# A change to a kernel

A Trainium2 kernel in Tile for eight cores. Each change is traced through the code before it is run; then its result is given, and at the end why.

## The inputs

From the reference program:

~~~python
kernel_name = 'mk_early_fusion_d1_tok_img768_r4_a2e494'
~~~

The reference program's inputs, by name, type and shape, before any split over the cores:

~~~text
x: bfloat16 [64, 1, 96, 96]
txt: bfloat16 [64, 128, 192]
L0_tok_W: bfloat16 [192, 256]
L0_attn_ln_g: bfloat16 [192]
L0_attn_ln_b: bfloat16 [192]
L0_attn_W_qkv: bfloat16 [192, 576]
L0_attn_b_qkv: bfloat16 [576]
L0_attn_qn_g: bfloat16 [16]
L0_attn_qn_b: bfloat16 [16]
L0_attn_kn_g: bfloat16 [16]
L0_attn_kn_b: bfloat16 [16]
L0_attn_W_proj: bfloat16 [192, 192]
L0_attn_b_proj: bfloat16 [192]
L0_ffn_gumbel_weights: bfloat16 [3]
L0_ffn_n1l_g: bfloat16 [192]
L0_ffn_n1l_b: bfloat16 [192]
L0_ffn_n1s_g: bfloat16 [192]
L0_ffn_n1s_b: bfloat16 [192]
L0_ffn_w_qkv: bfloat16 [192, 576]
L0_ffn_w_proj: bfloat16 [192, 192]
L0_ffn_b_proj: bfloat16 [192]
L0_ffn_n2l_g: bfloat16 [192]
L0_ffn_n2l_b: bfloat16 [192]
L0_ffn_n2s_g: bfloat16 [192]
L0_ffn_n2s_b: bfloat16 [192]
L0_ffn_w_fc1: bfloat16 [192, 768]
L0_ffn_b_fc1: bfloat16 [768]
L0_ffn_w_fc2: bfloat16 [768, 192]
L0_ffn_b_fc2: bfloat16 [192]
~~~

## The kernel

This version passes the check below.

~~~python
from concourse import act_sets, bass, mybir
from concourse.masks import make_identity
F32 = mybir.dt.float32
BF = mybir.dt.bfloat16
ACTF = mybir.ActivationFunctionType
ALU = mybir.AluOpType
AX = mybir.AxisListType
EPS = 1e-5
STAGGER = 7
PREP_AT = 8
MLP_LAG = 0
LN_EXP_SET = [a.name for a in act_sets.SETS].index("natural_log_exp_and_others")
VEC = ["attn_ln_g", "attn_ln_b", "ffn_n1s_g", "ffn_n1s_b", "ffn_n1l_g", "ffn_n1l_b",
       "ffn_n2s_g", "ffn_n2s_b", "ffn_n2l_g", "ffn_n2l_b"]
VI = {n: i for i, n in enumerate(VEC)}
def input_shard_spec():
    return {}
def kernel(tc, ins, outs):
    nc = tc.nc
    W = lambda n: ins["L0_" + n]
    out_d = outs[0]
    pid = nc.sync.partition_id()
    import contextlib
    es = contextlib.ExitStack()
    with es:
        cp = es.enter_context(tc.sbuf_pool(name="const", bufs=1))
        wp = es.enter_context(tc.sbuf_pool(name="work", bufs=2))
        pS = es.enter_context(tc.psum_pool(name="ps", bufs=2))
        pQ = es.enter_context(tc.psum_pool(name="pq", bufs=2))
        pM = es.enter_context(tc.psum_pool(name="pm", bufs=2))
        dp = es.enter_context(tc.tile_pool(name="dram", bufs=2, space=bass.MemoryType.DRAM))
        def c(shape, dt, name):
            return cp.tile(shape, dt, name=name)
        def ps_s(dt=F32):
            return pS.tile([128, 2, 512], dt, name="s", tag="s")
        def ps_o():
            return pM.tile([128, 512], F32, name="o", tag="m")
        def ps_q(shape, dt=F32):
            return pQ.tile(shape, dt, name="q", tag="q")
        def ps_m(shape, dt=F32):
            return pM.tile(shape, dt, name="m", tag="m")
        nc.scalar.add_instruction(mybir.InstLoadActFuncSet(
            name=nc.get_next_instruction_name(), engine=mybir.EngineType.Activation, act_func_set_id=LN_EXP_SET))
        xim = [c([128, 24, 96], BF, f"xim{i}") for i in range(2)]
        txt = [c([128, 2, 192], BF, f"txt{p}") for p in range(4)]
        h0s = [c([128, 192], F32, f"h0_{p}") for p in range(4)]
        for t in h0s:
            nc.vector.memset(t[:], 0.0)
        def load_img(i):
            src = ins["x"][bass.ds(pid * 4 + (32 if i == 0 else 0), 4)].rearrange(
                "b c (nh i) w -> i (b c nh) w", i=16)
            for jj in range(8):
                nc.sync.dma_start(out=xim[i][16 * jj:16 * jj + 16, :, 0:89], in_=src[:, :, jj:jj + 89])
        def load_txt(p):
            off = 32 + 2 * p if p < 2 else 2 * (p - 2)
            src = ins["txt"][bass.ds(pid * 4 + off, 2)].rearrange("b t c -> t b c")
            nc.sync.dma_start(out=txt[p][:], in_=src)
        wt_raw = c([128, 2, 256], BF, "wt_raw")
        nc.scalar.dma_start(out=wt_raw[:, 0], in_=W("tok_W")[0:128, :])
        nc.scalar.dma_start(out=wt_raw[0:64, 1], in_=W("tok_W")[128:192, :])
        load_txt(0)
        load_img(0)
        vrow = c([16, 192], BF, "vrow")
        for n in VEC[:2]:
            nc.scalar.dma_start(out=vrow[VI[n]:VI[n] + 1, :], in_=W(n)[:].unsqueeze(0))
        wq1_raw = c([128, 2, 576], BF, "wq1_raw")
        nc.scalar.dma_start(out=wq1_raw[:, 0], in_=W("attn_W_qkv")[0:128, :])
        nc.scalar.dma_start(out=wq1_raw[0:64, 1], in_=W("attn_W_qkv")[128:192, :])
        brow = c([65, 576], BF, "brow")
        nc.scalar.dma_start(out=brow[64:65, :], in_=W("attn_b_qkv")[:].unsqueeze(0))
        qkg = c([16, 3], BF, "qkg")
        for i, n in enumerate(["attn_qn_g", "attn_qn_b", "attn_kn_g"]):
            nc.sync.dma_start(out=qkg[:, i:i + 1], in_=W(n)[:].unsqueeze(1))
        for n in VEC[2:]:
            nc.sync.dma_start(out=vrow[VI[n]:VI[n] + 1, :], in_=W(n)[:].unsqueeze(0))
        load_txt(1)
        ident = c([128, 128], BF, "ident")
        make_identity(nc, ident[:])
        wp1_raw = c([65, 3, 192], BF, "wp1_raw")
        nc.vector.memset(wp1_raw[64:65, 1:3, :], 0.0)
        nc.gpsimd.dma_start(out=wp1_raw[64:65, 0, :], in_=W("attn_b_proj")[:].unsqueeze(0))
        nc.gpsimd.dma_start(out=wp1_raw[0:64], in_=W("attn_W_proj")[:, :].rearrange("(j p) c -> p j c", p=64))
        wq2_raw = c([128, 2, 576], BF, "wq2_raw")
        nc.gpsimd.dma_start(out=wq2_raw[:, 0], in_=W("ffn_w_qkv")[0:128, :])
        nc.gpsimd.dma_start(out=wq2_raw[0:64, 1], in_=W("ffn_w_qkv")[128:192, :])
        gum = c([128, 3], BF, "gum")
        nc.gpsimd.dma_start(out=gum[:], in_=W("ffn_gumbel_weights")[:].partition_broadcast(128))
        biasr = c([1, 192], BF, "biasr")
        nc.sync.dma_start(out=biasr[:], in_=W("ffn_b_fc2")[:].unsqueeze(0))
        load_img(1)
        load_txt(2)
        load_txt(3)
        wp2_raw = c([65, 3, 192], BF, "wp2_raw")
        nc.vector.memset(wp2_raw[64:65, 1:3, :], 0.0)
        nc.sync.dma_start(out=wp2_raw[64:65, 0, :], in_=W("ffn_b_proj")[:].unsqueeze(0))
        nc.sync.dma_start(out=wp2_raw[0:64], in_=W("ffn_w_proj")[:, :].rearrange("(j p) c -> p j c", p=64))
        w1_raw = c([128, 2, 768], BF, "w1_raw")
        nc.sync.dma_start(out=w1_raw[:, 0], in_=W("ffn_w_fc1")[0:128, :])
        nc.sync.dma_start(out=w1_raw[0:64, 1], in_=W("ffn_w_fc1")[128:192, :])
        w2_raw = c([128, 6, 192], BF, "w2_raw")
        nc.sync.dma_start(out=w2_raw[:], in_=W("ffn_w_fc2")[:, :].rearrange("(k p) c -> p k c", p=128))
        b1row = c([6, 128], BF, "b1row")
        nc.sync.dma_start(out=b1row[:], in_=W("ffn_b_fc1")[:].rearrange("(k p) -> k p", p=128))
        epsb = c([128, 1], F32, "epsb")
        nc.vector.memset(epsb[:], EPS)
        ones = c([1, 128], BF, "ones")
        nc.vector.memset(ones[:], 1.0)
        qh = [c([128, 24, 32], BF, f"qh{i}") for i in range(4)]
        for t in qh:
            nc.vector.memset(t[:], 0.0)
        Vt = [c([128, 3, 12, 32], BF, f"V{p}") for p in range(4)]
        for t in Vt:
            nc.vector.memset(t[:, :, :, 16:32], 0.0)
            nc.vector.memset(t[:, :, 0, 16:17], 1.0)
        OH = c([128, 6, 32], BF, "OH")
        nc.gpsimd.memset(OH[:], 0.0)
        nc.gpsimd.memset(OH[:, 0, 6:32], 1.0)
        for r in range(6):
            nc.gpsimd.memset(OH[:, r, r:r + 1], 1.0)
        OHT = c([128, 3, 32], BF, "OHT")
        nc.gpsimd.memset(OHT[:], 0.0)
        for j in range(3):
            nc.gpsimd.memset(OHT[0:36, j, j:j + 1], 1.0)
            nc.gpsimd.memset(OHT[64:100, j, j + 3:j + 4], 1.0)
        perm = c([65, 128], BF, "perm")
        nc.vector.memset(perm[:], 0.0)
        nc.vector.tensor_copy(perm[0:64].rearrange("p (g d) -> p g d", g=4)[:, :, 0:16],
                              ident[0:64, 0:64].rearrange("p (g d) -> p g d", g=4))
        nc.vector.memset(perm[64:65, 16:17], 1.0)
        rep = c([16, 128], BF, "rep")
        nc.vector.memset(rep[:], 0.0)
        for g in range(4):
            nc.vector.tensor_copy(rep[:, 32 * g:32 * g + 16], ident[0:16, 0:16])
        osb = [c([128, 3, 192], BF, f"osb{p}") for p in range(4)]
        for t in osb:
            nc.gpsimd.memset(t[:, 2, :], 0.0)
        wT = c([128, 2, 192], BF, "wT")
        wt_p = c([128, 2, 256], BF, "wt_p")
        for z, n in ((0, 128), (1, 64)):
            for k in range(2):
                nc.vector.tensor_copy(wt_p[0:n, z, 128 * k:128 * k + 128].rearrange("o (j i) -> o j i", j=8),
                                      wt_raw[0:n, z, :].rearrange("o (i k j) -> o k j i", k=2, j=8)[:, k])
        for k in range(2):
            t = ps_m([128, 192], BF)
            nc.tensor.transpose(t[:, 0:128], wt_p[:, 0, 128 * k:128 * k + 128], ident[:])
            nc.tensor.transpose(t[:, 128:192], wt_p[0:64, 1, 128 * k:128 * k + 128], ident[0:64, 0:64])
            nc.vector.tensor_copy(wT[:, k, :], t[:])
        vcol = c([128, 2, 10], BF, "vcol")
        def vec_cols(n0, n1):
            t = ps_m([128, 2, 16], BF)
            n = n1
            nc.tensor.transpose(t[:, 0, 0:n], vrow[0:n, 0:128], ident[0:n, 0:n])
            nc.tensor.transpose(t[0:64, 1, 0:n], vrow[0:n, 128:192], ident[0:n, 0:n])
            nc.vector.tensor_copy(vcol[:, 0, n0:n1], t[:, 0, n0:n1])
            nc.vector.tensor_copy(vcol[0:64, 1, n0:n1], t[0:64, 1, n0:n1])
        vec_cols(0, 2)
        WA = c([128, 2, 576], BF, "WA")
        def center(dst, src, rows, nm):
            r0, r1 = rows
            mean = wp.tile([128, 24], F32, name="cmean", tag="cmean")
            sv = src[r0:r1, 0:384].rearrange("p (h d) -> p h d", d=16)
            nc.vector.tensor_reduce(mean[r0:r1, :], sv, axis=AX.X, op=ALU.add)
            nc.vector.tensor_scalar(mean[r0:r1, :], mean[r0:r1, :], 1.0 / 16, None, op0=ALU.mult)
            nc.vector.tensor_tensor(
                dst[r0:r1, 0:384].rearrange("p (h d) -> p h d", d=16), sv,
                mean[r0:r1, :].unsqueeze(2).to_broadcast([r1 - r0, 24, 16]), ALU.subtract)
            nc.vector.tensor_copy(dst[r0:r1, 384:576], src[r0:r1, 384:576])
        for k, kk in ((0, 128), (1, 64)):
            wg = wp.tile([128, 576], F32, name="wg", tag="wg", bufs=1)
            nc.vector.tensor_scalar(wg[0:kk, :], wq1_raw[0:kk, k, :], vcol[0:kk, k, 0:1], None, op0=ALU.mult)
            center(WA[:, k, :], wg, (0, kk), f"w{k}")
        bps = ps_s()
        for n0, n1, b in ((0, 512, 0), (512, 576, 1)):
            nc.tensor.matmul(bps[64:65, b, 0:n1 - n0], lhsT=vcol[:, 0, 1:2], rhs=wq1_raw[:, 0, n0:n1], start=True, stop=False)
            nc.tensor.matmul(bps[64:65, b, 0:n1 - n0], lhsT=vcol[0:64, 1, 1:2], rhs=wq1_raw[0:64, 1, n0:n1], start=False, stop=True)
        bsum = c([65, 576], F32, "bsum")
        nc.vector.tensor_tensor(bsum[64:65, 0:512], bps[64:65, 0, :], brow[64:65, 0:512], ALU.add)
        nc.vector.tensor_tensor(bsum[64:65, 512:576], bps[64:65, 1, 0:64], brow[64:65, 512:576], ALU.add)
        center(WA[:, 1, :], bsum, (64, 65), "b")
        qk_ps = ps_m([128, 4])
        nc.tensor.matmul(qk_ps[:, 0:3], lhsT=rep[:], rhs=qkg[:], start=True, stop=True)
        qaff = c([128, 5], F32, "qaff")
        nc.vector.tensor_copy(qaff[:, 0:3], qk_ps[:, 0:3])
        nc.vector.tensor_scalar(qaff[:, 3:5], qaff[:, 0:2], qaff[:, 2:3], 0.25, op0=ALU.mult, op1=ALU.mult)
        def proj_w(raw, dst):
            t = ps_s()
            nc.tensor.matmul(t[:, 0, 0:384], lhsT=perm[:], rhs=raw[:, 0:2, :].rearrange("p j c -> p (j c)"), start=True, stop=True)
            nc.tensor.matmul(t[:, 1, 0:192], lhsT=perm[:], rhs=raw[:, 2, :], start=True, stop=True)
            nc.scalar.copy(dst[:, 0:2, :].rearrange("p j c -> p (j c)"), t[:, 0, 0:384])
            nc.scalar.copy(dst[:, 2, :], t[:, 1, 0:192])
        Wp1 = c([128, 3, 192], BF, "Wp1")
        xh_i = [0]
        lnb = c([128, 2], F32, "lnb")
        nc.vector.memset(lnb[:, 0:1], EPS * EPS)
        nc.vector.memset(lnb[:, 1:2], EPS)
        def rstd_of(mv, double, nm):
            l = wp.tile([128, 3], F32, name="l" + nm, tag="l" + nm)
            r = wp.tile([128, 3], F32, name="r" + nm, tag="r" + nm, bufs=4)
            i = 0 if double else 1
            nc.scalar.activation(l[:], mv[:, :, 1], ACTF.Ln, bias=lnb[:, i:i + 1], scale=(1.0 + EPS) if double else 1.0)
            nc.scalar.activation(r[:], l[:], ACTF.Exp, scale=-0.5)
            return r
        def layernorm(srcs, xT, x2, double):
            mv = wp.tile([128, 3, 2], F32, name="mv", tag="mv", bufs=4)
            st = wp.tile([128, 3, 6], F32, name="st", tag="st", bufs=4)
            for t in range(3):
                nc.vector.bn_stats(st[:, t, :], srcs[t])
            for t in range(3):
                nc.vector.bn_aggr(mv[:, t, :], st[:, t, :])
            nm = wp.tile([128, 3], F32, name="nm", tag="nm", bufs=4)
            nc.vector.tensor_scalar(nm[:], mv[:, :, 0], -1.0, None, op0=ALU.mult)
            rs = rstd_of(mv, double, "s")
            if x2 is not None:
                rs1 = rstd_of(mv, False, "s1")
            yield
            x = wp.tile([128, 3, 256], BF, name="xh", tag="xh", bufs=3)
            nc.gpsimd.memset(x[:, :, 193:256], 0.0)
            nc.gpsimd.memset(x[:, :, 192:193], 1.0)
            for t in range(3):
                nc.gpsimd.tensor_scalar(x[:, t, 0:192], srcs[t], nm[:, t:t + 1], rs[:, t:t + 1], op0=ALU.add, op1=ALU.mult)
            yield
            if x2 is not None:
                for t in range(3):
                    nc.gpsimd.tensor_scalar(x2[:, t, :], srcs[t], nm[:, t:t + 1], rs1[:, t:t + 1], op0=ALU.add, op1=ALU.mult)
            for t in range(3):
                tp = ps_m([128, 2, 128], BF)
                for k in range(2):
                    nc.tensor.transpose(tp[:, k, :], x[:, t, k * 128:(k + 1) * 128], ident[:])
                nc.vector.tensor_copy(xT[:, :, t * 128:(t + 1) * 128], tp[:])
            yield
        qh_i = [0]
        def new_xT():
            return wp.tile([128, 2, 384], BF, name="xT", tag="xT", bufs=4)
        def stage_A(p, st):
            hp = ps_m([128, 192])
            h0 = h0s[p]
            for a in range(2):
                b0 = (2 * (p % 2) + a) * 6
                for k in range(2):
                    c0 = b0 * 96 + 8 * k
                    lw = xim[p // 2].rearrange("p n w -> p (n w)")[:, c0:c0 + 561:16]
                    nc.tensor.matmul(hp[64 * a:64 * a + 36, :], lhsT=lw, rhs=wT[:, k, :], start=(k == 0), stop=(k == 1))
                nc.vector.tensor_copy(h0[64 * a:64 * a + 36, :], hp[64 * a:64 * a + 36, :])
            yield
            srcs = [txt[p][:, 0, :], txt[p][:, 1, :], h0[:, :]]
            xT = new_xT()
            yield from layernorm(srcs, xT, None, True)
            ssq = wp.tile([128, 3, 24], F32, name="ssq", tag="ssq", bufs=4)
            lnv = wp.tile([128, 3, 24], F32, name="lnv", tag="lnv", bufs=4)
            rst = wp.tile([128, 3, 24], F32, name="rst", tag="rst", bufs=4)
            qT = wp.tile([128, 3, 328], BF, name="qT", tag="qT", bufs=3)
            kT = wp.tile([128, 3, 328], BF, name="kT", tag="kT", bufs=3)
            for t in range(3):
                yield "acq"
                qk = ps_q([128, 384])
                for k, kk in ((0, 128), (1, 65)):
                    nc.tensor.matmul(qk[:], lhsT=xT[0:kk, k, t * 128:(t + 1) * 128], rhs=WA[0:kk, k, 0:384], start=(k == 0), stop=(k == 1))
                qkv = qk.rearrange("p (h d) -> p h d", d=16)
                sq = wp.tile([128, 24, 16], BF, name="sq", tag="sq")
                nc.scalar.activation(sq[:], qkv, ACTF.Square)
                nc.vector.tensor_reduce(ssq[:, t, :], sq[:], axis=AX.X, op=ALU.add)
                value(p, xT, WA[:, :, 384:576], t)
                yield
                nc.scalar.activation(lnv[:, t, :], ssq[:, t, :], ACTF.Ln, bias=epsb[:], scale=1.0 / 16)
                nc.scalar.activation(rst[:, t, :], lnv[:, t, :], ACTF.Exp, scale=-0.5)
                yield
                q_ = qh[qh_i[0] % 4]
                qh_i[0] += 1
                nc.vector.tensor_tensor(q_[:, :, 0:16], qkv, rst[:, t, :].unsqueeze(2).to_broadcast([128, 24, 16]), ALU.mult)
                yield "rel"
                tp = ps_m([128, 6, 128], BF)
                for i in range(6):
                    nc.tensor.transpose(tp[:, i, :], q_[:, 4 * i:4 * i + 4, :].rearrange("p h d -> p (h d)"), ident[:])
                if t < 2:
                    qd, kd = qT[:, :, 164 * t:164 * t + 128], kT[:, :, 164 * t:164 * t + 128]
                    qs, ks = tp[:, 0:3, :], tp[:, 3:6, :]
                else:
                    qd, kd = [z.rearrange("p j (a n) -> p j a n", a=2)[:, :, :, 128:164] for z in (qT, kT)]
                    qs, ks = [tp[:, 3 * z:3 * z + 3, :].rearrange("p j (a n) -> p j a n", a=2)[:, :, :, 0:36] for z in range(2)]
                nc.vector.tensor_scalar(qd, qs, qaff[:, 3:4], qaff[:, 4:5], op0=ALU.mult, op1=ALU.add)
                nc.scalar.copy(kd, ks)
                yield
            st.update(srcs=srcs, qT=qT, kT=kT)
        def value(p, xT, w, t):
            vp = ps_m([128, 192])
            for k, kk in ((0, 128), (1, 65)):
                nc.tensor.matmul(vp[:], lhsT=xT[0:kk, k, t * 128:(t + 1) * 128], rhs=w[0:kk, k, :], start=(k == 0), stop=(k == 1))
            nc.vector.tensor_copy(Vt[p][:, t, :, 0:16], vp.rearrange("p (h d) -> p h d", d=16))
        def attention(p, st):
            qT, kT = st["qT"], st["kT"]
            big = wp.tile([128, 6, 2, 328], BF, name="big", tag="big", bufs=4)
            bigf = big.rearrange("p k i n -> p (k i n)").rearrange("p (a g n) -> p a g n", a=2, g=4)
            Pm = [bigf[:, 0], bigf[:, 1]]
            for a in range(2):
                P = Pm[a]
                for u in range(2):
                    s = ps_s()
                    for j in range(3):
                        for gg in range(2):
                            g = 2 * u + gg
                            nc.tensor.matmul(s[:, gg, j * 164:(j + 1) * 164],
                                             lhsT=kT[32 * g:32 * g + 16, j, 164 * a:164 * a + 128],
                                             rhs=qT[32 * g:32 * g + 16, j, 164 * a:164 * a + 164],
                                             start=(j == 0), stop=(j == 2), skip_group_check=True)
                    nc.scalar.activation(P[:, 2 * u:2 * u + 2, :], s[:, :, 0:492], ACTF.Exp)
                    yield
            Pt = wp.tile([128, 4, 492], BF, name="Pt", tag="Pt", bufs=3)
            for u in range(2):
                s = ps_s()
                for j in range(3):
                    for a in range(2):
                        m = 64 if a == 0 else 36
                        for gg in range(2):
                            g = 2 * u + gg
                            nc.tensor.matmul(s[64 * a:64 * a + m, gg, j * 164:(j + 1) * 164],
                                             lhsT=kT[32 * g:32 * g + 16, j, 164 * a + 128:164 * a + 128 + m],
                                             rhs=qT[32 * g:32 * g + 16, j, 164 * a:164 * a + 164],
                                             start=(j == 0), stop=(j == 2), skip_group_check=True)
                nc.scalar.activation(Pt[0:100, 2 * u:2 * u + 2, :], s[0:100, :, 0:492], ACTF.Exp)
                yield
            D = ps_o()
            for r in range(6):
                a, j = divmod(r, 3)
                for g in range(4):
                    nc.tensor.matmul(D[32 * g:32 * g + 32, 0:164], lhsT=OH[:, r, :], rhs=Pm[a][:, g, j * 164:(j + 1) * 164],
                                     start=(r == 0), stop=False, skip_group_check=True, tile_position=(0, 32 * g))
            for j in range(3):
                for g in range(4):
                    nc.tensor.matmul(D[32 * g:32 * g + 32, 0:164], lhsT=OHT[0:100, j, :], rhs=Pt[0:100, g, j * 164:(j + 1) * 164],
                                     start=False, stop=(j == 2), skip_group_check=True, tile_position=(0, 32 * g))
            ld = wp.tile([128, 164], F32, name="ld", tag="ld", bufs=3)
            rd = wp.tile([128, 164], BF, name="rd", tag="rd", bufs=3)
            nc.scalar.activation(ld[:], D[:, 0:164], ACTF.Ln)
            nc.scalar.activation(rd[:], ld[:], ACTF.Exp, scale=-1.0)
            R = wp.tile([128, 6, 164], BF, name="RD", tag="RD", bufs=2)
            rdd = dp.tile([4, 32, 164], BF, name="rdd", tag="rdd")
            nc.sync.dma_start(out=rdd.rearrange("g r n -> (g r) n"), in_=rd[:])
            nc.sync.dma_start(out=R[:], in_=rdd[:, 0:6, :].rearrange("g r n -> g (r n)").unsqueeze(1).to_broadcast([4, 32, 984]))
            for _ in range(4):
                yield "lag"
            OT = wp.tile([128, 3, 328], BF, name="OT", tag="OT", bufs=2)
            for a in range(2):
                O = ps_o()
                for j in range(3):
                    for g in range(4):
                        h = 4 * j + g
                        nc.tensor.matmul(O[32 * g:32 * g + 32, j * 164:(j + 1) * 164], lhsT=Vt[p][:, a, h, :], rhs=Pm[a][:, g, j * 164:(j + 1) * 164],
                                         start=(j == 0), stop=False, skip_group_check=True, tile_position=(0, 32 * g))
                for j in range(3):
                    for g in range(4):
                        h = 4 * j + g
                        nc.tensor.matmul(O[32 * g:32 * g + 32, j * 164:(j + 1) * 164], lhsT=Vt[p][64 * a:64 * a + 36, 2, h, :], rhs=Pt[64 * a:64 * a + 36, g, j * 164:(j + 1) * 164],
                                         start=False, stop=(j == 2), skip_group_check=True, tile_position=(64 * a, 32 * g))
                nc.vector.tensor_tensor(OT[:, :, 164 * a:164 * a + 164], O[:, 0:492].rearrange("p (j n) -> p j n", j=3),
                                        R[:, 3 * a:3 * a + 3, :], ALU.mult)
                yield
            st["OT"] = OT
        def proj(st, w, resid, dst):
            OT = st["OT"]
            for t in range(3):
                y = ps_m([128, 192])
                if t < 2:
                    parts = ((0, 128, 164 * t, 128),)
                else:
                    parts = ((0, 64, 128, 64), (64, 100, 292, 36))
                for r0, r1, c0, m in parts:
                    for j in range(3):
                        nc.tensor.matmul(y[r0:r1, :], lhsT=OT[:, j, c0:c0 + m], rhs=w[:, j, :], start=(j == 0), stop=(j == 2))
                n = 128 if t < 2 else 100
                nc.vector.tensor_tensor(dst[0:n, t, :], y[0:n, :], resid[t][0:n], ALU.add)
            yield
        h1s = [c([128, 3, 192], F32, f"h1_{p}") for p in range(4)]
        for t in h1s:
            nc.gpsimd.memset(t[96:128, 2, :], 0.0)
        def stage_C(p, st):
            h1 = h1s[p]
            grp = 0 if p < 2 else 1
            xT = new_xT()
            x2 = wp.tile([128, 3, 192], F32, name="x2", tag="x2", bufs=4)
            yield from layernorm([h1[:, t, :] for t in range(3)], xT, x2, True)
            qT = wp.tile([128, 3, 328], BF, name="qT", tag="qT", bufs=3)
            kT = wp.tile([128, 3, 328], BF, name="kT", tag="kT", bufs=3)
            for j in range(3):
                for dst, w in ((qT, Wq2[grp]), (kT, Wk2[grp])):
                    s = ps_m([128, 2, 164])
                    first = True
                    for k, kk in ((0, 128), (1, 65)):
                        lw = w[0:kk, k, j * 128:(j + 1) * 128]
                        nc.tensor.matmul(s[:, :, 0:128], lhsT=lw, rhs=xT[0:kk, k, 0:256], start=first, stop=(k == 1), skip_group_check=True)
                        nc.tensor.matmul(s[:, :, 128:164], lhsT=lw, rhs=xT[0:kk, k, 256:384].rearrange("p (a n) -> p a n", a=2)[:, :, 0:36],
                                         start=False, stop=(k == 1), skip_group_check=True)
                        first = False
                    if dst is qT:
                        nc.vector.tensor_copy(dst[:, j, :], s.rearrange("p a n -> p (a n)"))
                    else:
                        nc.scalar.copy(dst[:, j, :], s.rearrange("p a n -> p (a n)"))
                value(p, xT, Wv2[grp], j)
                yield
            st.update(x2=x2, qT=qT, kT=kT)
        xTE = [c([128, 2, 384], BF, f"xTE{p}") for p in range(4)]
        def stage_E1(p, st):
            y2 = st["x2"]
            nc.gpsimd.tensor_tensor(h1s[p][:], h1s[p][:], y2[:], ALU.add)
            yield from layernorm([y2[:, t, :] for t in range(3)], xTE[p], None, False)
        def mlp(grp):
            ps = (0, 1) if grp == 0 else (2, 3)
            xTs = [xTE[p] for p in ps]
            variants = [(0, ((0, 128), (1, 64)), 192), (1, ((0, 96),), 96), (2, ((0, 64),), 64)] if grp == 0 else [(0, ((0, 128), (1, 64)), 192)]
            hT = []
            for v, ks, wd in variants:
                h = wp.tile([128, 6, 2, 328], BF, name="big", tag="big", bufs=4)
                hT.append(h)
                for kh in range(6):
                    s = ps_s()
                    for i in range(2):
                        first = True
                        for k, kk in ks:
                            lw = W1[grp][0:kk, k, kh * 128:(kh + 1) * 128]
                            nc.tensor.matmul(s[:, i, 0:256], lhsT=lw, rhs=xTs[i][0:kk, k, 0:256], start=first, stop=False, skip_group_check=True)
                            nc.tensor.matmul(s[:, i, 256:328].rearrange("p (a n) -> p a n", a=2), lhsT=lw,
                                             rhs=xTs[i][0:kk, k, 256:384].rearrange("p (a n) -> p a n", a=2)[:, :, 0:36],
                                             start=False, stop=True, skip_group_check=True)
                            first = False
                    col = v if grp == 0 else 3
                    nc.scalar.activation(h[:, kh, :, :], s[:, :, 0:328], ACTF.Gelu, bias=b1c[:, kh, col:col + 1])
                    yield
            yield
            for i, p in enumerate(ps):
                for t in range(3):
                    y = ps_m([128, 192])
                    parts = ((0, 128, 128 * t, 128),) if t < 2 else ((0, 64, 256, 64), (64, 100, 292, 36))
                    for r0, r1, c0, m in parts:
                        first = True
                        for v, ks, wd in variants:
                            w = W2s[v] if grp == 0 else w2_raw
                            for kh in range(6):
                                nc.tensor.matmul(y[r0:r1, 0:wd], lhsT=hT[v][:, kh, i, c0:c0 + m], rhs=w[:, kh, 0:wd], start=first, stop=False, skip_group_check=True)
                                first = False
                        nc.tensor.matmul(y[r0:r1, :], lhsT=ones[:, 0:m], rhs=b2r[:, grp, :], start=False, stop=True, skip_group_check=True)
                    n = 128 if t < 2 else 100
                    nc.vector.tensor_tensor(osb[p][0:n, t, :], y[0:n, :], h1s[p][0:n, t, :], ALU.add)
                    yield
                sends.append(p)
        sends = []
        def send(p):
            ev = wp.tile([128, 8, 576], BF, name="ev", tag="ev")
            with tc.collective(replica_groups=[list(range(8))], shared_outs=[ev[:]], sems=1) as cc:
                (recv,) = cc.sems
                inc = 16
                cc.remote_dma_broadcast_einops(ev[:], osb[p].rearrange("p t c -> p (t c)"), remote_sem=recv, repeat="R p f -> S p R f")
                cc.wait_inc(recv, inc, acquire=[ev[:]])
            lo = 32 if p < 2 else 0
            view = out_d[lo:lo + 32].rearrange("(r f) t c -> f t r c", f=4)
            for a in range(2):
                f = 2 * (p % 2) + a
                nc.sync.dma_start(out=view[f, 36:164], in_=ev[:, :, a * 192:(a + 1) * 192])
                nc.sync.dma_start(out=view[f, 0:36], in_=ev[64 * a:64 * a + 36, :, 384:576])
        Wq2, Wk2, Wv2, W1 = [], [], [], []
        def prep2():
            vec_cols(2, 10)
            for grp, nm in ((0, "n1s"), (1, "n1l")):
                ig, ib = VI[f"ffn_{nm}_g"], VI[f"ffn_{nm}_b"]
                wq, wk, wv = c([128, 2, 384], BF, f"wq2_{grp}"), c([128, 2, 384], BF, f"wk2_{grp}"), c([128, 2, 192], BF, f"wv2_{grp}")
                nc.gpsimd.memset(wq[:], 0.0)
                nc.gpsimd.memset(wk[:], 0.0)
                for k, kk in ((0, 128), (1, 64)):
                    for dst, o, sc in ((wq, 0, 0.25), (wk, 192, 1.0)):
                        nc.gpsimd.tensor_scalar(dst[0:kk, k, :].rearrange("p (h d) -> p h d", d=32)[:, :, 0:16],
                                                wq2_raw[0:kk, k, o:o + 192].rearrange("p (h d) -> p h d", d=16),
                                                vcol[0:kk, k, ig:ig + 1], sc, op0=ALU.mult, op1=ALU.mult)
                    nc.gpsimd.tensor_scalar(wv[0:kk, k, :], wq2_raw[0:kk, k, 384:576], vcol[0:kk, k, ig:ig + 1], 1.0, op0=ALU.mult, op1=ALU.mult)
                bps = ps_s()
                for o, b in ((0, 0), (384, 1)):
                    nc.tensor.matmul(bps[64:65, b, 0:192], lhsT=vcol[:, 0, ib:ib + 1], rhs=wq2_raw[:, 0, o:o + 192], start=True, stop=False)
                    nc.tensor.matmul(bps[64:65, b, 0:192], lhsT=vcol[0:64, 1, ib:ib + 1], rhs=wq2_raw[0:64, 1, o:o + 192], start=False, stop=True)
                nc.vector.tensor_scalar(wq[64:65, 1, :].rearrange("p (h d) -> p h d", d=32)[:, :, 0:16],
                                        bps[64:65, 0, 0:192].rearrange("p (h d) -> p h d", d=16), 0.25, None, op0=ALU.mult)
                nc.vector.tensor_copy(wv[64:65, 1, :], bps[64:65, 1, 0:192])
                Wq2.append(wq); Wk2.append(wk); Wv2.append(wv)
                yield
        gf = c([128, 3], F32, "gf")
        WpL, WpS = c([128, 3, 192], BF, "WpL"), c([128, 3, 192], BF, "WpS")
        b2r = c([1, 2, 192], BF, "b2r")
        b1c = c([128, 6, 4], F32, "b1c")
        W2s = []
        def mask_row(dst, src, n):
            nc.gpsimd.tensor_scalar(dst[:, 0:64], src[:, 0:64], gf[0:n, 2:3], 1.0, op0=ALU.mult, op1=ALU.mult)
            nc.gpsimd.tensor_scalar(dst[:, 64:96], src[:, 64:96], gf[0:n, 1:2], 1.0, op0=ALU.mult, op1=ALU.mult)
            nc.gpsimd.tensor_scalar(dst[:, 96:192], src[:, 96:192], gf[0:n, 0:1], 1.0, op0=ALU.mult, op1=ALU.mult)
        def prep3():
            nc.gpsimd.tensor_copy(gf[:, 0:1], gum[:, 0:1])
            nc.gpsimd.tensor_tensor(gf[:, 1:2], gf[:, 0:1], gum[:, 1:2], ALU.add)
            nc.gpsimd.tensor_tensor(gf[:, 2:3], gf[:, 1:2], gum[:, 2:3], ALU.add)
            proj_w(wp2_raw, WpL)
            yield
            mask_row(WpS[:, 0, :], WpL[:, 0, :], 128)
            nc.gpsimd.tensor_scalar(WpS[:, 1, :], WpL[:, 1, :], gf[:, 0:1], 1.0, op0=ALU.mult, op1=ALU.mult)
            nc.gpsimd.tensor_scalar(WpS[0:64, 1, 0:96], WpL[0:64, 1, 0:96], gf[0:64, 1:2], 1.0, op0=ALU.mult, op1=ALU.mult)
            nc.gpsimd.tensor_scalar(WpS[:, 2, :], WpL[:, 2, :], gf[:, 0:1], 1.0, op0=ALU.mult, op1=ALU.mult)
            mask_row(b2r[:, 0, :], biasr[:], 1)
            nc.gpsimd.tensor_copy(b2r[:, 1, :], biasr[:])
            yield
        def prep4():
            for grp, nm in ((0, "n2s"), (1, "n2l")):
                ig = VI[f"ffn_{nm}_g"]
                w = c([128, 2, 768], BF, f"w1_{grp}")
                for k, kk in ((0, 128), (1, 64)):
                    nc.gpsimd.tensor_scalar(w[0:kk, k, :], w1_raw[0:kk, k, :], vcol[0:kk, k, ig:ig + 1], 1.0, op0=ALU.mult, op1=ALU.mult)
                W1.append(w)
                yield
            B4 = c([128, 2, 4], BF, "B4")
            isb, ilb = VI["ffn_n2s_b"], VI["ffn_n2l_b"]
            nc.gpsimd.memset(B4[:], 0.0)
            nc.gpsimd.tensor_copy(B4[:, 0, 0:1], vcol[:, 0, isb:isb + 1])
            nc.gpsimd.tensor_copy(B4[0:64, 1, 0:1], vcol[0:64, 1, isb:isb + 1])
            nc.gpsimd.tensor_copy(B4[0:96, 0, 1:2], vcol[0:96, 0, isb:isb + 1])
            nc.gpsimd.tensor_copy(B4[0:64, 0, 2:3], vcol[0:64, 0, isb:isb + 1])
            nc.gpsimd.tensor_copy(B4[:, 0, 3:4], vcol[:, 0, ilb:ilb + 1])
            nc.gpsimd.tensor_copy(B4[0:64, 1, 3:4], vcol[0:64, 1, ilb:ilb + 1])
            t = ps_m([128, 16], BF)
            nc.tensor.transpose(t[:, 0:6], b1row[:], ident[0:6, 0:6])
            b1t = c([128, 6], F32, "b1t")
            nc.vector.tensor_copy(b1t[:], t[:, 0:6])
            bp = ps_m([128, 6, 4])
            for kh in range(6):
                nc.tensor.matmul(bp[:, kh, :], lhsT=w1_raw[:, 0, kh * 128:(kh + 1) * 128], rhs=B4[:, 0, :], start=True, stop=False)
                nc.tensor.matmul(bp[:, kh, :], lhsT=w1_raw[0:64, 1, kh * 128:(kh + 1) * 128], rhs=B4[0:64, 1, :], start=False, stop=True)
            nc.vector.tensor_tensor(b1c[:], bp[:], b1t[:].unsqueeze(2).to_broadcast([128, 6, 4]), ALU.add)
            for v, wd in ((0, 192), (1, 96), (2, 64)):
                w = c([128, 6, wd], BF, f"w2s_{v}")
                nc.gpsimd.tensor_scalar(w[:], w2_raw[:, :, 0:wd], gum[:, v:v + 1], 1.0, op0=ALU.mult, op1=ALU.mult)
                W2s.append(w)
                yield
        def pair(p):
            st = {}
            grp = 0 if p < 2 else 1
            yield from stage_A(p, st)
            yield from attention(p, st)
            yield from proj(st, Wp1, st["srcs"], h1s[p])
            yield from stage_C(p, st)
            yield from attention(p, st)
            x2 = st["x2"]
            yield from proj(st, WpS if grp == 0 else WpL, [x2[:, t, :] for t in range(3)], x2)
            yield from stage_E1(p, st)
        def preps():
            proj_w(wp1_raw, Wp1)
            yield
            yield from prep2()
            yield from prep3()
            yield from prep4()
        ET = mybir.EngineType
        with tc.manual_schedule(engines={ET.PE, ET.Activation, ET.DVE, ET.Pool, ET.SP}):
            streams = [[pair(p), 0, STAGGER * p] for p in range(4)]
            streams.insert(1, [preps(), 0, PREP_AT])
            tokens = 2
            waiting = set()
            tick = 0
            live = list(streams)
            while live:
                for sm in list(live):
                    if tick < sm[2]:
                        continue
                    if id(sm) in waiting:
                        if tokens == 0:
                            continue
                        waiting.discard(id(sm))
                        tokens -= 1
                    try:
                        r = next(sm[0])
                    except StopIteration:
                        live.remove(sm)
                        continue
                    if r == "acq":
                        waiting.add(id(sm))
                    elif r == "rel":
                        tokens += 1
                tick += 1
            live = [mlp(0), mlp(1)]
            while live:
                for g in list(live):
                    if g is not live[0] and tick < MLP_LAG:
                        continue
                    try:
                        next(g)
                    except StopIteration:
                        live.remove(g)
                tick += 1
        for p in sends:
            send(p)
~~~

## The check

Each version is built for the chip and then run in the instruction-level simulator with its race detector on. The run must end, and the outputs must be finite and agree with the reference within bounds. A version can fail by a data race, a semaphore race, a deadlock, NaN or inf, wrong values, a read of memory that it has not written, or a refusal by the build. The simulator fills memory that was never written with NaN and refuses most reads of bytes that still belong to an earlier tile. Tile gives a tile its slot at its first write; tiles of one tag take their slots in the order in which the code first writes them, while other ready work may be reordered; a deadlock over slots is found when the kernel is built.

## Change 1, to the kernel above

~~~diff
--- before.py
+++ after.py
@@ -6,7 +6,7 @@
 ALU = mybir.AluOpType
 AX = mybir.AxisListType
 EPS = 1e-5
-STAGGER = 7
+STAGGER = 12
 PREP_AT = 8
 MLP_LAG = 0
 LN_EXP_SET = [a.name for a in act_sets.SETS].index("natural_log_exp_and_others")
~~~

### Trace

1. One hunk: `STAGGER = 7` becomes `STAGGER = 12`. It feeds `[pair(p), 0, STAGGER * p]`, so pairs 1, 2, 3 start at ticks 12, 24, 36 instead of 7, 14, 21. No shape, address or semaphore is edited. The issue order under `manual_schedule` moves, and with it the overlap of tiles in tags `qT`, `kT`, `big`, `Pt`, `RD`, `OT`, `xT`, `x2`, `q`, `s`, `m`.

2. Local ticks of one pair, counting yields: hp at 0; layernorm 1, 2, 3; first "acq" at 4; qk 5, Ln/Exp 6, "rel" 7, transposes 8; the next t at 9-13, the last at 14-18. Attention: scores 19-22, Pt 23-24, D and lags 25-28, O at 29-30, proj 31. stage_C: layernorm 32-34, j loop 35-37. Second attention: 38-41, 42-43, 44-47, 48-49, proj 50, E1 51-53. Pair p adds 12p, provided no token stalls.

3. Do tokens stall a pair? qk is held over local 5-7, 10-12, 15-17. Pair 1 resumes first at 17, when pair 0 does its last "rel". Pair 2 resumes at 29 and pair 1 releases last at 29. With `tokens = 2` there is always one left, so step 2 holds. Tag `q` has two slots and never more than two holders.

4. Can a Python list be indexed too early? `preps` still starts at 8: proj_w at 8, prep2 at 9-10, prep3 at 11-12, prep4 at 13-17. The first `Wq2[grp]` is read at 35, `Wp1` at 31, `WpS` at 50. Later pairs only read later. Closed.

5. `big`, `bufs=4`: live 19-30 and 38-49, plus 12p. In order: p0 19-30, p1 31-42, p0 38-49, p2 43-54, p1 50-61, p3 55-66, p2 62-73, p3 74-85. At most two or three overlap. The mlp loop comes after and takes three plus one, as four slots allow.

6. `qT` and `kT`, `bufs=3`: the first write is at 8 (not at the tile() call), the last matmul read at 24; in stage_C 35 to 43. Intervals: p0A 8-24, p1A 20-36, p2A 32-48, p0C 35-43, p3A 44-60, p1C 47-55, p2C 59-67, p3C 71-79. At 35-36, p1A, p2A and p0C are live: three. At 47-48, p2A, p3A and p1C: three.

7. Does p1C at 47 have to take p2A's slot, whose last read is at 48? In strict rotation it would: the sixth tile follows the third, the DVE copy would wait for PE reads issued a tick later, and `value`'s `m` tile would stall PE behind that copy. Slots however come from a free pool, and p0C's last PE read (43) stands before p1C's matmul at 47 in PE order, so its slot is free. First writes keep one engine per tag: DVE for `qT`, ACT for `kT`. The count fits exactly.

8. `Pt`, `bufs=3`: 23-30, 35-42, 42-49, 47-54, 54-61, 59-66, 66-73, 78-85. At most two live beyond a shared tick, so three suffice.

9. `RD`, `bufs=2`: p0 25-30, p1 37-42, p0 44-49, p2 49-54, p1 56-61, p3 61-66, p2 68-73. At tick 49 p0 reads for the last time and p2 writes the other slot. `OT`, `bufs=2`: 29-31, 41-43, 48-50, 53-55, 60-62, 65-67; disjoint.

10. `xT`, `bufs=4`: 3-15, 15-27, 27-39, 34-37, 39-51, 46-49; at most two overlap. `x2` has four slots for four pairs. `ssq`, `lnv`, `rst` span about 12 ticks with four slots. `xh` lives for ticks 2-3 and its like.

11. PSUM: every `s` and `m` tile is filled and drained within one tick; the banks are 4 + 2 + 2 = 8 as before.

12. Can values move? `qh` is rewritten in rotation, written at local 7 and read at 8; even when other pairs use the next entries, its tracked reads order the next write. `Vt[p]`, `h1s[p]` and `xTE[p]` belong to one pair whose own order is unchanged.

13. Forecast: the riskiest new access is the stage_C write of `qT`/`kT` by pair 1 at tick 47, with exactly three live tiles; p0C's release at 43 supplies the slot. A deadlock remains only if slots rotated strictly. A pass is expected.

Verdict before the run: it passes the check (chance of passing: 80 in 100).

### Result

The version passed the check.

## Why change 1 passed

A near version deadlocked:

~~~text
concourse.bass_interp.DeadlockException: Deadlock detected!
Tile q_770 (needed by I-771, InstMatmult from kernel.py::257) is waiting for a slot of tag 'q' (without tag= or offset=, a tile's tag is its name) of pool 'pq' (bufs=2); all of that tag's slots are held by q_724, q_750.
Tile qT_667 (needed by I-767, InstTensorScalarPtr from kernel.py::280) is waiting for a slot of tag 'qT' (without tag= or offset=, a tile's tag is its name) of pool 'work' (bufs=3); all of that tag's slots are held by qT_383, qT_441, qT_564.
If the tiles on a line above must be live at the same time, raise bufs= for their tag or give some of them another tag.
[cut]
~~~

From that version to this one:

~~~diff
--- before.py
+++ after.py
@@ -7,5 +7,5 @@
 AX = mybir.AxisListType
 EPS = 1e-5
-STAGGER = 3
+STAGGER = 12
 PREP_AT = 8
 MLP_LAG = 0
~~~

The tightest place that the stagger moves is tag `qT` (and `kT`), `bufs=3`. A tile is live from its first copy to the last `Pt` score matmul: local ticks 8 to 24 in `stage_A`, 35 to 43 in `stage_C`. `STAGGER = 12` gives 8-24, 20-36, 32-48 and 44-60 for the first kind and 35-43, 47-55, 59-67 and 71-79 for the second. The peak is exactly three, at 35-36 and 47-48, and each first write finds a slot that is still unused or whose last read is already earlier in issue order.

With `STAGGER = 3`, recounting with `tokens = 2`, pair 3 writes its `qT` at tick 17 while pair 0 reads its own until 25. Four tiles are then live for three slots. The message says so: `qT_667` waits, its slots held by `qT_383`, `qT_441` and `qT_564`.

The order inside `manual_schedule` is fixed, so the DVE stops at I-767. By the same recount `q_724` is pair 0's and `q_750` pair 2's, and the DVE reads that would free them come at ticks 18 and 19, behind it, so I-771 on PE waits for a `q` slot, and pair 0's score matmuls, which would free a `qT` slot, stand behind I-771. That closes the cycle. The rule comes from the message and the code: with a fixed issue order, tiles live together must not exceed `bufs` where the reads that would free a slot stand behind the write that waits for it.

On a chip. No chip run of this version is shown, and a pass in the simulator leaves that open.

The trace in hindsight. Step 6 decided it: its intervals recount exactly and give three live `qT` tiles against `bufs=3`. Step 7 took slots from a free pool, and step 13 still left open whether they rotate strictly. The sixth tile would then have waited for the third, read until 48; the `qT` and `kT` copies would have held both `m` slots, and `value` would have stalled PE. The pass shows it did not wait that way. Slots freed at 36 and 43 serve the first writes at 44 and 47, so the doubt in step 13 closes too. No step rested on left-out lines.

To carry over. When only the stagger of interleaved streams under a fixed issue order changes, recompute for each tag the ticks from first write to last read, second uses by the same stream included, and compare the peak with `bufs`.
